# A change to a kernel

A Trainium2 kernel in raw Bass. Each change is traced through the code before it is run; then its result is given, and at the end why.

## The inputs

From the reference program:

~~~python
kernel_name = 'mk_gps_d1_gnn_r8_a1f707'
~~~

The reference program's inputs, by name, type and shape:

~~~text
x: float32 [1250, 512]
src: int32 [40000]
dst: int32 [40000]
edge_attr_20: float32 [40000, 20]
edge_attr_3: float32 [40000, 3]
edge_weight: float32 [40000]
L0_gnn_W_in2f_s: float32 [128, 128]
L0_gnn_W_in2f_v: float32 [128, 128]
L0_gnn_Wf1: float32 [20, 128]
L0_gnn_bf1: float32 [128]
L0_gnn_Wf2: float32 [128, 768]
L0_gnn_bf2: float32 [768]
L0_gnn_W1_s: float32 [256, 128]
L0_gnn_W1_v: float32 [256, 128]
L0_gnn_W2_s: float32 [128, 128]
L0_gnn_W2_v: float32 [128, 128]
L0_mix_Wq: float32 [512, 512]
L0_mix_bq: float32 [512]
L0_mix_Wk: float32 [512, 512]
L0_mix_bk: float32 [512]
L0_mix_Wv: float32 [512, 512]
L0_mix_bv: float32 [512]
L0_mix_Wo: float32 [512, 512]
L0_mix_bo: float32 [512]
L0_mix_gamma: float32 [512]
L0_mix_beta: float32 [512]
L0_ffn_router_w: float32 [8, 512]
L0_ffn_w_gate: float32 [8, 512, 1024]
L0_ffn_w_up: float32 [8, 512, 1024]
L0_ffn_w_down: float32 [8, 1024, 512]
~~~

## The kernel

This version passes the check below. Parts that the changes do not touch are left out, as marked.

~~~python
from contextlib import ExitStack
import concourse.bass as bass
from concourse import mybir
import numpy as np
F32 = mybir.dt.float32
BF16 = mybir.dt.bfloat16
I32 = mybir.dt.int32
U32 = mybir.dt.uint32
ALU = mybir.AluOpType
ACT = mybir.ActivationFunctionType
AX = mybir.AxisListType
P = 128
N, D = 1250, 512
NC_, CR = 10, 125
DJ = D // P
E = 40000
EP, EC = 125, 320
assert EP * EC == E
EF = E // P
ELAST = E - EF * P
EK = EF + 1
assert 0 < ELAST < P and EK <= EC
QC = 4
NQ = -(-EK // QC)
FG = 4
GC = FG * QC
NF = -(-NQ // FG)
W = 32
NG = -(-N // P)
TS = P // W
NB = NG * TS
assert N <= W * NB
DIV_S = 16
DIV_M = -(-2 ** DIV_S // NB)
assert N * DIV_M < 2 ** 24 and all((n * DIV_M) >> DIV_S == n // NB for n in range(N))
NS = 6 * TS
PASS_S, PASS_M = 16, 10923
MAXIT = -(-(E // P + 1 + NG) * TS // NS)
MINIT = -(-E // (P * NS))
SMAX = (MAXIT + 1) * NS // TS
assert all((x * PASS_M) >> PASS_S == x // (NS // TS) for x in range(SMAX + NS)) and SMAX * PASS_M < 2 ** 24
SCOLS = -(-SMAX // P)
ZB = 3
SC = 16
R = 20
REC = 32
RC, RONE, RY = 20, 21, 24
RO, RDST, RECW = P, 2 * P, 2 * P + 4
NT = E // P + 1 + NB + 1
GR = 16
GT = P // GR
ZG = -(-(NB + 1) * GT // P)
ZR = NB * GR // P
ZI = ZG + ZR
H = 8
EX, HID = 8, 1024
HM = HID // P
BLK = 128
NBLK = 2 * N // BLK + EX
# ... lines 60 to 62 left out
EPS = 1e-5
COLS = [(0, 500), (500, 500), (1000, 250)]
BIG = 3.0e38
C_ID, C_TRI, C_IOTA = 0, P, 2 * P
C_REV = C_IOTA + NB
C_ONE = C_REV + EX
C_TILE = C_ONE + P
C_RANK = C_TILE + SCOLS
NKEEP = C_RANK + P
C_TRI2 = NKEEP
C_PICK = C_TRI2 + P
C_REACH = C_PICK + ZI * NB
C_SPARE = C_REACH + ZI
C_OWN = C_SPARE + ZI
C_SEL = C_OWN + ZI
C_COL = C_SEL + NB
C_DUMP = C_COL + P + NB - 1
NCONST = C_DUMP + NBLK + 1
# ... lines 81 to 108 left out
    def __init__(self, eng, sem):
        self.eng, self.sem, self.n = eng, sem, 0
    def __call__(self, ins):
        self.n += 1
        ins.then_inc(self.sem, 1)
        self.eng.wait_ge(self.sem, self.n)
def gps_layer(nc, t, out):
    ctx = ExitStack()
    with ctx:
        def sb(name, shape, dt=F32):
            return ctx.enter_context(nc.sbuf_tensor(name, shape, dt))
        def sem(name):
            return ctx.enter_context(nc.semaphore(name))
        table = nc.dram_tensor("node_table", (N, D), F32, kind="Internal").ap()
        edge_list = nc.dram_tensor("edge_list", ((NT + ZG * GR + ZR) * P, RECW), F32, kind="Internal").ap()
        z_rows = nc.dram_tensor("z_rows", (N + P, D), F32, kind="Internal").ap()
        slot_list = nc.dram_tensor("slot_list", ((NBLK + 1) * BLK, 2), F32, kind="Internal").ap()
        acc = nc.dram_tensor("out_sums", (N + P, D), F32, kind="Internal").ap()
        psum = ctx.enter_context(nc.psum_tensor("psum", [P, 8 * 512], F32))
# ... lines 128 to 152 left out
        def wait_alone(eng, s, value):
            eng.wait_ge(s, value)
            eng.sem_inc(passed, 1)
# ... lines 156 to 161 left out
        with ExitStack() as inner:
            def sbi(name, shape, dt=F32):
                return inner.enter_context(nc.sbuf_tensor(name, shape, dt))
# ... lines 165 to 242 left out
            QS = [(m, n0, nn) for m in range(DJ) for n0, nn in COLS]
            HP = bank[6:8]
            CC, MM = 64, 5
            PB, TQ = (bank[0], bank[1], bank[2], bank[4]), bank[3]
            TAB = (bank[0], bank[1], bank[2], bank[4], bank[5])
            RING = len(PB)
            POS_AT = {u: range((u - 1) * 4, u * 4) for u in range(1, 11)}
            STAT_AT = {2: (0, 1), 3: (2, 3), 4: (4, 5), 5: (6, 7), 6: (8, 9)}
            ROOT_AT = 7
            NORM_AT = {8: (0, 1), 9: (2, 3), 10: (4, 5), 11: (6, 7), 12: (8, 9)}
            SORT_AT = 17
            TURN_AT = {11 + c: c for c in range(NC_)}
            TURN_END = 11 + NC_
            TABS_AT = TURN_END + 2
            K_AT = {TURN_END + 3 + 2 * c: c for c in range(NC_)}
            V_AT = {TURN_END + 4 + 2 * c: c for c in range(NC_)}
            KV_END = TURN_END + 2 * NC_ + 3
            Q_AT = {KV_END + 1 + i: i for i in range(len(QS))}
            HEAD_AT = {KV_END + 1 + len(QS) + 2 * c: c for c in range(NC_)}
            PROJ_AT = {u + 1: c for u, c in HEAD_AT.items()}
            PROJ_END = max(PROJ_AT) + 1
            CLEAR_AT = {3 + 2 * d: d for d in range(ZG)}
            KEYS_IN, ZEROS_OUT, QUERIES_IN = 6, 8, 16
            assert PROJ_END <= NQ
            with nc.Block() as block:
                @block.sync
                def _(sp):
# ... lines 270 to 278 left out
                    def edges(g):
                        c0, n_ = g * GC, min(GC, EF - g * GC)
                        sp.dma_start(raw[:, g % 2, 0:n_, :], rows_[0:P * EF, :].rearrange("(p t) r -> p t r", t=EF)[:, c0:c0 + n_, :]).then_inc(raw_in[g % 2], 16)
                        if c0 + n_ == EF:
                            sp.dma_start(raw[:ELAST, g % 2, n_, :], rows_[P * EF:E, :]).then_inc(raw_in[g % 2], 16)
# ... lines 284 to 297 left out
                    for u in range(NQ):
# ... lines 299 to 309 left out
                        if u == ZEROS_OUT:
                            sp.wait_ge(quad_mm, u)
                            sp.dma_start(z_rows[N:N + P, :], zeros[:, 0:D]).then_inc(zeros_out, 16)
                            sp.dma_start(acc[N:N + P, :], zeros[:, 0:D]).then_inc(zeros_out, 16)
                            sp.wait_ge(dump_made, 1)
                            sp.dma_start(slot_list.rearrange("(p b) o -> p (b o)", p=P), dump[:].rearrange("p b o -> p (b o)")).then_inc(zeros_out, 16)
                        if u == QUERIES_IN:
                            sp.wait_ge(quad_mm, u)
# ... lines 318 to 337 left out
                @block.gpsimd
                def _(pool):
                    nc.gpsimd.memset(half[:], 0.5)
                    nc.gpsimd.memset(wf1[:], 0.0).then_inc(wf1_clear, 1)
                    nc.gpsimd.memset(zeros, 0.0).then_inc(zeros_made, 1)
                    pool.wait_ge(zero_idx, 1)
                    pool.wait_ge(zeros_made, 1)
                    def clear_rows(d):
                        src_, dst_ = (zeros, edge_list.rearrange("(g a) r -> g (a r)", a=GR)) if d < ZG else (zeros[:, 0:RECW], edge_list)
                        nc.gpsimd.indirect_dma_start(out=dst_, out_offset=bass.IndirectOffsetOnAxis(ap=zero_at[:, d:d + 1].bitcast(U32), axis=0),
                                                     in_=src_, in_offset=None).then_inc(zeroed, 16)
                    for d in range(ZG, ZI):
                        clear_rows(d)
                    for u in range(NQ):
                        if u == 0:
                            pool.wait_ge(placed_cols, 1)
                        if u == CC // QC:
                            pool.wait_ge(placed_cols, 2)
                        pool.wait_ge(x_read, u + 1)
                        for j in range(min(QC, EK - u * QC)):
                            c = u * QC + j
                            n_ = P if c < EF else ELAST
                            nc.gpsimd.indirect_dma_start(
                                out=edge_list, out_offset=bass.IndirectOffsetOnAxis(ap=place[:n_, c:c + 1].bitcast(U32), axis=0),
                                in_=rec[:n_, u % 3, j, :], in_offset=None).then_inc(placed[u % 3], 16)
                        if u in CLEAR_AT:
                            clear_rows(CLEAR_AT[u])
                @block.tensor
                def _(pe):
# ... lines 367 to 383 left out
                    def position(n_, b, c0, c1):
                        if n_ >= RING:
                            pe.wait_ge(pos_read, n_ - RING + 1)
                        nc.tensor.matmul(PB[n_ % RING][:, 0:c1 - c0], tri_b[:], member[:, b, c0:c1], start=True, stop=False)
                        nc.tensor.matmul(PB[n_ % RING][:, 0:c1 - c0], sel_b[:, b:b + 1].to_broadcast([P, P]), base[:, c0:c1],
                                         start=False, stop=True).then_inc(pos_mm, 1)
                    def turn_x(c):
                        pe.wait_ge(mean_s, c + 1)
# ... lines 392 to 533 left out
                    def lengths(g):
                        act.wait_ge(sq_done, g + 1)
                        alink(nc.scalar.activation(rn[:, g % 2, :], rn[:, g % 2, :], ACT.Ln))
                        nc.scalar.activation(rn[:, g % 2, :], rn[:, g % 2, :], ACT.Exp, scale=-0.5).then_inc(inv_len, 1)
# ... lines 538 to 564 left out
                    def copy_table(c):
                        act.wait_ge(table_mm, c + 1)
                        if c >= 2:
                            act.wait_ge(table_out[c % 2], 16 * (c // 2))
                        nc.scalar.mul(tab[:CR, c % 2, :], bank[2][:CR, :], float(P) ** -0.5).then_inc(table_copied, 1)
# ... lines 570 to 594 left out
                    def root(c):
                        r = rstd[:CR, c:c + 1]
                        act.wait_ge(mvar, c + 1)
                        alink(nc.scalar.activation(r, r, ACT.Ln))
                        nc.scalar.activation(r, r, ACT.Exp, scale=-0.5).then_inc(mroot, 1)
# ... lines 600 to 674 left out
                    def position(n_, b, c0, c1):
                        dve.wait_ge(pos_mm, n_ + 1)
                        if n_ >= 2:
                            dve.wait_ge(pos_read, n_ - 1)
                        nc.vector.copy_predicated(place_f[:, n_ % 2, c0:c1], member[:, b, c0:c1].bitcast(mybir.dt.uint16),
                                                  PB[n_ % RING][:, 0:c1 - c0]).then_inc(pos_read, 1)
# ... lines 681 to 723 left out
                    def keys(c):
                        dve.wait_ge(k_mm, c + 1)
                        nc.vector.tensor_tensor(kt_[:CR, c % 2, :], bank[c % 2][:CR, :], rows[:CR, 0, :], ALU.add).then_inc(k_biased, 1)
                    def constants_in(c):
                        dve.wait_ge(table_mm, NC_)
                        nc.vector.tensor_tensor(xn[:CR, c, :], xn[:CR, c, :], rows[:CR, 2, :], ALU.add).then_inc(added_in, 1)
                        nc.vector.tensor_tensor(xrow[:CR, c, :], xrow[:CR, c, :], rows[:CR, 4, :], ALU.add).then_inc(added_in, 1)
# ... lines 731 to 748 left out
                    def query_bias(i):
                        m, n0, nn = QS[i]
                        dve.wait_ge(q_mm, i + 1)
                        nc.vector.tensor_scalar(qT[:, m, n0:n0 + nn], bank[i % 2][:, 0:nn], bq[:, m:m + 1], None, ALU.add).then_inc(q_biased, 1)
                    def query_rows(i):
                        m, n0, nn = QS[i]
                        q = qT[:, m, n0:n0 + nn]
                        dve.wait_ge(q_exp, i + 1)
                        nc.vector.scalar_tensor_tensor(q, q, 0.0, qe[:, i % 2, 0:nn], ALU.max, ALU.add).then_inc(q_rows, 1)
# ... lines 758 to 785 left out
                    def mixed(c):
                        yy = y[:CR, c % 2, :]
                        dve.wait_ge(mroot, c + 1)
                        link(nc.vector.tensor_scalar(yy, yy, mv[:CR, c, 0:1], rstd[:CR, c:c + 1], ALU.subtract, ALU.mult))
                        link(nc.vector.tensor_tensor(yy, yy, rows[:CR, 3, :], ALU.mult))
                        link(nc.vector.tensor_tensor(xrow[:CR, c, :], xrow[:CR, c, :], yy, ALU.add))
# ... lines 792 to 904 left out
        halves = [w_ctx.enter_context(nc.sbuf_tensor(n_, [P, max(3 * DJ * HID, NG * 8 * P)], F32)) for n_ in ("shared0", "shared")]
# ... lines 906 to 912 left out
        with ExitStack() as agg_ctx:
            agg = shared[:, 0:NG * 8 * P].rearrange("p (g c) -> p g c", g=NG)
            with ExitStack() as edge_ctx:
                def sbe(name, shape, dt=F32):
                    return edge_ctx.enter_context(nc.sbuf_tensor(name, shape, dt))
                NU = NS // TS
                G = 8
                LEAD = 3
# ... lines 921 to 928 left out
                WP, TP = bank[0:4], bank[4:6]
                SUMS = psum[:, 6 * 512:8 * 512]
                def offsets(eng, groups):
                    return {(g, j): eng.value_load(perm[0:1, g * TS + j:g * TS + j + 1], min_val=0, max_val=NB - 1) for g in groups for j in range(TS)}
                BY_ACT = 3
                at_a, at_v = {}, {}
                def n_passes(eng):
                    return eng.value_load(passes[0:1, 0:1], min_val=MINIT, max_val=MAXIT)
                with nc.Block() as block:
                    @block.sync
                    def _(sp):
                        n = n_passes(sp)
                        def load(u, st, read):
                            tiles = [sp.value_load(st_tile[0:1, j, bass.ds(st, 1)], min_val=0, max_val=NT - 1) for j in range(TS)]
                            if read is not None:
                                wait_alone(sp, summed, read)
                            for j in range(TS):
                                sp.dma_start(er[:, u, j, :], edge_list[bass.ds(tiles[j] * P, P), :]).then_inc(rec_in[u], 16)
                        sp.wait_ge(zeroed, 16 * ZI)
                        for i in range(3):
                            sp.wait_ge(placed[i], 16 * sum(min(QC, EK - u * QC) for u in range(i, NQ, 3)))
                        for u in range(NU - 1):
                            load(u, u, None)
                        with sp.Fori(0, n) as it:
                            for u in range(NU):
                                load((u + NU - 1) % NU, it * NU + (u + NU - 1), it * NU + (u + 2))
                    @block.gpsimd
                    def _(pool):
                        n = n_passes(pool)
                        def gather(k):
                            ix = er[:, k // TS, k % TS, RDST:RDST + 1].bitcast(U32)
                            nc.gpsimd.indirect_dma_start(out=gat[:, k % G, :], out_offset=None, in_=table,
                                                         in_offset=bass.IndirectOffsetOnAxis(ap=ix, axis=0)).then_inc(gathered[k % G], 16)
                        for k in range(G - 1):
                            if k % TS == 0:
                                pool.wait_ge(rec_in[k // TS], 16 * TS)
                            gather(k)
                        with pool.Fori(0, n) as it:
                            for k in range(NS):
                                k7 = k + G - 1
                                if k7 % TS == 0:
                                    wait_alone(pool, rec_in[(k7 // TS) % NU], it * (16 * TS) + 16 * TS * (1 + k7 // NS))
                                wait_alone(pool, made, it * (2 * NS) + (2 * k + 1))
                                gather(k7 % NS)
                    @block.scalar
                    def _(act):
                        n = n_passes(act)
                        def copy_hidden(u, st):
                            act.wait_ge(turned_h, st + 1)
                            act.wait_ge(w_mm, st * TS + TS)
                            nc.scalar.copy(hT[:, u % 2, :], TP[u % 2][:]).then_inc(h_done, 1)
                        def seed(k, q):
                            if not (isinstance(q, int) and q < TS):
                                act.wait_ge(made, q * 2 - 2 * (TS - 1))
                            nc.scalar.copy(WP[k % TS][:], bias[:]).then_inc(seeded, 1)
                        def store_sums(st):
                            b = act.value_load(st_group[0:1, bass.ds(st, 1)], min_val=0, max_val=NG - 1)
                            act.wait_ge(summed, st + 3)
                            act.wait_ge(sums_read, st + 1)
                            nc.scalar.copy(agg[:, bass.ds(b, 1), :].rearrange("p b c -> p (b c)"), SUMS).then_inc(sums_read, 1)
                        act.sem_inc(sums_read, 1)
                        at_a.update(offsets(act, range(NG)))
                        act.wait_ge(opened, 1)
                        for k in range(TS):
                            seed(k, k)
                        for st in range(2):
                            copy_hidden(st, st)
                        for k in range(TS, TS + LEAD):
                            seed(k, k)
                        with act.Fori(0, n) as it:
                            for u in range(NU):
                                for j in range(TS):
                                    k = u * TS + j + LEAD
                                    seed(k, it * NS + (k + TS))
                                    if j == 1:
                                        copy_hidden(u, it * NU + (u + 2))
                                store_sums(it * NU + u)
                    @block.vector
                    def _(dve):
                        n = n_passes(dve)
                        def messages(k, q, st, landed):
                            m, w, g = msg[:, k % (2 * TS)], WP[k % TS], gat[:, k % G, :]
                            dve.wait_ge(w_mm, q + (2 * TS + 1))
                            dve.wait_ge(gathered[k % G], landed)
                            dve.wait_ge(summed, st + 1)
                            nc.vector.tensor_tensor(m[:, 0:8:7, :], g[:, 0:P].unsqueeze(1).to_broadcast([P, 2, P]),
                                                    w[:, 0:2 * P].rearrange("p (a f) -> p a f", a=2), ALU.mult).then_inc(made, 1)
                            nc.vector.tensor_tensor(m[:, 1:7, :].rearrange("p (a i) f -> p a i f", a=2),
                                                    g[:, P:D].rearrange("p (i f) -> p i f", i=3).unsqueeze(1).to_broadcast([P, 2, 3, P]),
                                                    w[:, 2 * P:4 * P].rearrange("p (a f) -> p a f", a=2).unsqueeze(2).to_broadcast([P, 2, 3, P]),
                                                    ALU.mult).then_inc(made, 1)
                        nc.vector.memset(msg[:, 0, 0:4, :], 0.0).then_inc(msg_clear, 1)
                        at_v.update(offsets(dve, range(BY_ACT, NG)))
                        dve.wait_ge(opened, 1)
                        for k in range(LEAD):
                            messages(k, k, 0, 16)
                        with dve.Fori(0, n) as it:
                            for k in range(NS):
                                kl = k + LEAD
                                messages(kl % NS, it * NS + kl, it * NU + kl // TS, it * (16 * NS // G) + 16 * (1 + kl // G))
                    @block.tensor
                    def _(pe):
                        n = n_passes(pe)
                        def turn_hidden(u, st, landed):
                            pe.wait_ge(rec_in[u], landed)
                            for j in range(TS):
                                ins = nc.tensor.transpose(TP[u % 2][:, j * P:(j + 1) * P], er[:, u, j, 0:P], ident)
                            ins.then_inc(turned_h, 1)
                        def filters(k):
                            nc.tensor.matmul(WP[k % TS][:], hT[:, (k // TS) % 2, (k % TS) * P:(k % TS + 1) * P], wf2[:],
                                             start=False, stop=True, skip_group_check=True).then_inc(w_mm, 1)
                        def sums(u, st):
                            pe.wait_ge(made, st * (2 * TS) + 2 * TS)
                            pe.wait_ge(sums_read, st + 1)
                            for j in range(TS):
                                nc.tensor.matmul(SUMS[j * W:(j + 1) * W, 0:4 * P], er[:, u, j, RO:RO + W],
                                                 msg[:, (u % 2) * TS + j, 0:4, :].rearrange("p c f -> p (c f)"),
                                                 start=False, stop=True, skip_group_check=True)
                            for v in range(1, 4):
                                for j in range(TS):
                                    ins = nc.tensor.matmul(SUMS[j * W:(j + 1) * W, 4 * P:8 * P].rearrange("w (c f) -> w c f", f=P)[:, 0:v + 1:v, :],
                                                           er[:, u, j, RO + v * W:RO + (v + 1) * W],
                                                           msg[:, (u % 2) * TS + j, 3 + v:8:4 - v, :],
                                                           start=False, stop=(v == 3), skip_group_check=True)
                            ins.then_inc(summed, 1)
                        pe.sem_inc(w_mm, 2 * TS)
                        pe.sem_inc(summed, 2)
                        for k in range(TS):
                            nc.tensor.matmul(WP[k][:], ident, wf2[:], start=True, stop=True)
                        pe.wait_ge(msg_clear, 1)
                        for k in range(2):
                            ins = nc.tensor.matmul(SUMS[:, k * 4 * P:(k + 1) * 4 * P], ident, msg[:, 0, 0:4, :].rearrange("p c f -> p (c f)"),
                                                   start=True, stop=True)
                        ins.then_inc(opened, 1)
                        for st in range(2):
                            turn_hidden(st, st, 16 * TS)
                        pe.wait_ge(h_done, 1)
                        pe.wait_ge(seeded, LEAD)
                        for k in range(LEAD):
                            filters(k)
                        with pe.Fori(0, n) as it:
                            for u in range(NU):
                                st = it * NU + u
                                pe.wait_ge(seeded, st * TS + TS)
                                filters(u * TS + LEAD)
                                pe.wait_ge(h_done, st + 2)
                                pe.wait_ge(seeded, st * TS + (TS + LEAD))
                                for k in range(LEAD):
                                    filters((u + 1) * TS + k)
                                turn_hidden((u + 2) % NU, st + 2, it * (16 * TS) + 16 * TS * (1 + (u + 2) // NU))
                                sums(u, st)
            aggT = agg_ctx.enter_context(nc.sbuf_tensor("aggT", [P, 8, NG * P], F32))
            agg_turned, placed_a, placed_b, placed_c, w_scaled, parted = (sem(n_) for n_ in (
                "sums_turned", "sums_placed_a", "sums_placed_b", "sums_placed_c", "node_weights", "groups_parted"))
            with nc.Block() as block:
                def place_sums(copy, at, i, g, half_, done):
                    src = bank[i % 4 * 2 + half_][:].rearrange("p (c j w) -> p c w j", c=4, j=TS)
                    for j in range(TS):
                        ins = copy(aggT[:].rearrange("p c (w b) -> p c w b", b=NB)[:, half_ * 4:half_ * 4 + 4, :, bass.ds(at[g, j], 1)], src[:, :, :, j:j + 1])
                    ins.then_inc(done, 1)
                @block.sync
                def _(sp):
                    n = n_passes(sp)
                    for u in range(NU):
                        wait_alone(sp, rec_in[u], n * (16 * TS) + (16 * TS if u < NU - 1 else 0))
                    for k in range(G):
                        wait_alone(sp, gathered[k], n * (16 * NS // G) + (16 if k < G - 1 else 0))
                    for w, view, nj in w_views:
                        sp.dma_start(w[0], view[:, 0:nj, :]).then_inc(w_in_s[0], 16)
                @block.vector
                def _(dve):
                    a, b = float(2 * P) ** -0.5, float(P) ** -0.5
                    def part(g):
                        nc.vector.tensor_tensor(agg[:, g, :], agg[:, g, :], agg[:, g - 1, :], ALU.subtract).then_inc(parted, 1)
                    part(NG - 1)
                    part(NG - 2)
                    for i, g in enumerate(reversed(range(NG))):
                        if g - 2 >= 1:
                            part(g - 2)
                        if g >= BY_ACT:
                            dve.wait_ge(agg_turned, i + 1)
                            place_sums(nc.vector.tensor_copy, at_v, i, g, 1, placed_b)
                    nc.vector.tensor_scalar(w1[:, 0, :], w1[:, 0, :], Y0 * a, None, ALU.mult)
                    nc.vector.tensor_scalar(w1[:, 1, :], w1[:, 1, :], a / float(np.sqrt(3.0)), None, ALU.mult)
                    nc.vector.tensor_scalar(w1[:, 2, :], w1[:, 2, :], a, None, ALU.mult)
                    nc.vector.tensor_scalar(w1[:, 3, :], w1[:, 3, :], Y0 * a, None, ALU.mult)
                    nc.vector.tensor_scalar(w2[:], w2[:], b, None, ALU.mult).then_inc(w_scaled, 1)
                @block.tensor
                def _(pe):
                    for i, g in enumerate(reversed(range(NG))):
                        pe.wait_ge(parted, min(i + 1, NG - 1))
                        if i >= 4:
                            pe.wait_ge(placed_a, i - 3)
                            pe.wait_ge(placed_b, i - 3)
                        for c in range(8):
                            ins = nc.tensor.transpose(psum[:, (i % 4) * 1024 + c * P:(i % 4) * 1024 + (c + 1) * P], agg[:, g, c * P:(c + 1) * P], ident)
                        ins.then_inc(agg_turned, 1)
                @block.scalar
                def _(act):
                    for i, g in enumerate(reversed(range(NG))):
                        act.wait_ge(agg_turned, i + 1)
                        place_sums(nc.scalar.copy, at_a, i, g, 0, placed_a)
                        if g < BY_ACT:
                            place_sums(nc.scalar.copy, at_a, i, g, 1, placed_c)
            with ExitStack() as node_ctx:
                def sbn(name, shape, dt=F32):
                    return node_ctx.enter_context(nc.sbuf_tensor(name, shape, dt))
# ... lines 1136 to 1140 left out
                RT = [P, NC_, EX]
# ... lines 1142 to 1160 left out
                OUTS = 4
                REACH = [(n0 + nn) // CR for n0, nn in COLS]
                AT = 3
                with nc.Block() as block:
                    @block.sync
                    def _(sp):
                        sp.dma_start(tok[:CR, :], t["token_cols"]).then_inc(tok_in, 16)
                        for w, view, nj in w_views:
                            sp.dma_start(w[1], view[:, nj:2 * nj, :]).then_inc(w_in_s[1], 16)
                        for c in range(NC_):
                            sp.wait_ge(x2_done, c + 1)
                            sp.dma_start(acc[c * CR:(c + 1) * CR, :], xrow[:CR, c, :]).then_inc(acc_in, 16)
                            sp.wait_ge(z_done, c + 1)
                            sp.dma_start(z_rows[c * CR:(c + 1) * CR, :], z[:CR, c % ZB, :]).then_inc(z_out[c % ZB], 16)
                        for u in range(ZB):
                            sp.wait_ge(z_out[u], 16 * len(range(u, NC_, ZB)))
                        sp.wait_ge(acc_in, 16 * NC_)
                    @block.tensor
                    def _(pe):
                        def layer(k):
                            n0, nn = COLS[k]
                            for o in range(OUTS):
                                n_ = k * OUTS + o
                                if n_ >= 2:
                                    pe.wait_ge(n_copied, n_ - 1)
                                a0, a1 = (0, 4) if o == 0 else (4 + o, o)
                                w0 = 0 if o == 0 else 2
                                nc.tensor.matmul(bank[n_ % 2][:, 0:nn], w1[:, w0, :], aggT[:, a0, n0:n0 + nn], start=True, stop=False)
                                nc.tensor.matmul(bank[n_ % 2][:, 0:nn], w1[:, w0 + 1, :], aggT[:, a1, n0:n0 + nn], start=False,
                                                 stop=True).then_inc(n_mm, 1)
                        def second_layer(c):
                            k = next(i for i, r in enumerate(REACH) if c < r)
                            pe.wait_ge(n_copied, (k + 1) * OUTS)
                            pe.wait_ge(s_done, k + 1)
                            if c >= 2:
                                pe.wait_ge(x2_done, c - 1)
                            for o in range(4):
                                lhs = sT[:, c * CR:(c + 1) * CR] if o == 0 else vT[:, o - 1, c * CR:(c + 1) * CR]
                                ins = nc.tensor.matmul(bank[2 + c % 2][:CR, o * P:(o + 1) * P], lhs, w2[:, min(o, 1), :], start=True, stop=True)
                            ins.then_inc(g_mm, 1)
                        def turn(c):
                            pe.wait_ge(z_done, c + 1)
                            if c >= 2:
                                pe.wait_ge(z_turned, c - 1)
                            for j in range(DJ):
                                ins = nc.tensor.transpose(bank[4 + c % 2][:, j * CR:(j + 1) * CR], z[:CR, c % ZB, j * P:(j + 1) * P],
                                                          const[:CR, C_ID:C_ID + CR])
                            ins.then_inc(z_turn, 1)
                        def logits(c):
                            pe.wait_ge(z_turned, c + 1)
                            for j in range(DJ):
                                ins = nc.tensor.matmul(bank[6][:CR, c * EX:(c + 1) * EX], zc[:, c % 2 * DJ + j, :], routw[:, j, :],
                                                       start=(j == 0), stop=(j == DJ - 1))
                            ins.then_inc(l_mm, 1)
                        layer(0)
                        second_layer(0)
                        second_layer(1)
                        layer(1)
                        for c in range(NC_ + 2):
                            if c + 2 < NC_:
                                second_layer(c + 2)
                            if 1 <= c <= NC_:
                                turn(c - 1)
                            if c >= 2:
                                logits(c - 2)
                            if c == AT:
                                layer(2)
                        pe.wait_ge(m_done, 1)
                        by_e = mtot[:CR].rearrange("p c e -> p e c")
                        nc.tensor.matmul(bank[5][:, 0:NC_ * EX], const[:CR, C_ONE:C_ONE + P], by_e, start=True, stop=True).then_inc(p_mm2, 1)
                        nc.tensor.matmul(bank[7][:CR, 0:NC_ * EX], const[:CR, C_TRI:C_TRI + CR], by_e, start=True, stop=True).then_inc(p_mm2, 1)
                    @block.scalar
                    def _(act):
                        nc.scalar.preload_act_table_set("natural_log_exp_and_others")
                        def layer(k):
                            n0, nn = COLS[k]
                            for o in range(OUTS):
                                n_ = k * OUTS + o
                                act.wait_ge(n_mm, n_ + 1)
                                ps = bank[n_ % 2][:, 0:nn]
                                if o:
                                    nc.scalar.copy(vT[:, o - 1, n0:n0 + nn], ps).then_inc(n_copied, 1)
                                    continue
                                if k:
                                    act.wait_ge(s_done, k)
                                l = s_l[:, 0:nn]
                                nc.scalar.activation(s_r[:, 0:nn], ps, ACT.Relu)
                                nc.scalar.activation(l, ps, ACT.Abs).then_inc(n_copied, 1)
                                act.wait_ge(n_copied, n_ + 1)
                                nc.scalar.activation(l, l, ACT.Exp, scale=-1.0).then_inc(s_step, 1)
                                act.wait_ge(s_step, k + 1)
                                nc.scalar.activation(l, l, ACT.Ln, bias=1.0).then_inc(s_soft, 1)
                        def copy_turned(c):
                            act.wait_ge(z_turn, c + 1)
                            if c >= 2:
                                act.wait_ge(l_mm, c - 1)
                            nc.scalar.copy(zc[:, c % 2 * DJ:(c % 2 + 1) * DJ, :], bank[4 + c % 2][:, 0:DJ * CR].rearrange("p (j n) -> p j n", j=DJ)).then_inc(z_turned, 1)
                        layer(0)
                        layer(1)
                        def root(c):
                            act.wait_ge(nvar, c + 1)
                            nc.scalar.activation(rstd[:CR, c:c + 1], rstd[:CR, c:c + 1], ACT.Ln).then_inc(nlog, 1)
                            act.wait_ge(nlog, c + 1)
                            nc.scalar.activation(rstd[:CR, c:c + 1], rstd[:CR, c:c + 1], ACT.Exp, scale=-0.5).then_inc(nroot, 1)
                        root(0)
                        for c in range(NC_):
                            if c + 1 < NC_:
                                root(c + 1)
                            if c >= 1:
                                copy_turned(c - 1)
                            if c == AT:
                                layer(2)
                        copy_turned(NC_ - 1)
                        act.wait_ge(d_done, 1)
                        nc.scalar.activation(dd[:CR, :], dd[:CR, :], ACT.Exp).then_inc(e_done, 1)
                    @block.vector
                    def _(dve):
# ... lines 1278 to 1287 left out
                        def soft(k):
                            n0, nn = COLS[k]
                            dve.wait_ge(s_soft, k + 1)
                            nc.vector.scalar_tensor_tensor(sT[:, n0:n0 + nn], s_r[:, 0:nn], LOG2, s_l[:, 0:nn],
                                                           ALU.subtract, ALU.add).then_inc(s_done, 1)
# ... lines 1293 to 1320 left out
                        R_ = [CR, NC_, EX]
# ... lines 1322 to 1336 left out
                        link(nc.vector.tensor_tensor(cnt_f[:], before[:, NC_:NC_ * EX + 1:NC_], before[:, 0:NC_ * EX:NC_], ALU.subtract))
                        link(nc.vector.tensor_scalar(cnt_i[:], cnt_f[:], 1.0, float(BLK - 1), ALU.max, ALU.add))
                        link(nc.vector.tensor_scalar(cnt_i[:], cnt_i[:], BLK.bit_length() - 1, None, ALU.arith_shift_right))
                        link(nc.vector.tensor_copy(cnt_f[:], cnt_i[:]))
                        link(nc.vector.tensor_tensor_scan(start_f[:, 1:], cnt_f[:], zero80[:, 0:EX], 0.0, ALU.add, ALU.max))
                        link(nc.vector.scalar_tensor_tensor(off_e[:], start_f[:, 0:EX], float(BLK), before[:, 0:NC_ * EX:NC_], ALU.mult, ALU.subtract))
                        nc.vector.tensor_copy(starts[:], start_f[0:1, :])
                        dve.wait_ge(p_mm2, 2)
                        by_c = lambda a: a.rearrange("p (e c) -> p c e", c=NC_)
                        link(nc.vector.tensor_tensor(pos[:CR], by_c(bank[7][:CR, 0:NC_ * EX]), by_c(before[:CR, 0:NC_ * EX]), ALU.add))
                        link(nc.vector.tensor_tensor(pos[:CR], pos[:CR], off_e[:CR, :].unsqueeze(1).to_broadcast(R_), ALU.add))
# ... lines 1348 to 1352 left out
                        link(nc.vector.reciprocal(pair[:CR, 0, :, 1], mx[:CR]))
                        link(nc.vector.tensor_tensor(pair[:CR, 1, :, 1], dd[:CR], pair[:CR, 0, :, 1], ALU.mult))
        with ExitStack() as inner:
            def sbi(name, shape, dt=F32):
                return inner.enter_context(nc.sbuf_tensor(name, shape, dt))
            ids = sbi("ids", [P, 2])
            to = sbi("to", [P, 2])
            first_ids = sbi("first_ids", [P, 2], I32)
            near = sbi("near", [P, 2, NC_])
            rank_in = sbi("rank_in", [P, 2, NC_])
            pick = sbi("pick", [P, 2, NC_, P], BF16)
            zb = sbi("zb", [P, D])
            zT = sbi("zT", [P, DJ, BLK])
            zN = sbi("zN", [P, DJ, BLK])
            sg = sbi("sg", [P, 4, BLK])
            hid = sbi("hid", [P, HM, BLK])
            yo = sbi("yo", [P, D])
            yraw = sbi("yraw", [P, D])
            ids_in, z_in, turned, zt_done, gu_mm, silu_done, hid_slots, y_mm, y_bank, y_out = (sem(n_) for n_ in (
                "ids_loaded", "tokens_gathered", "tokens_turned", "tokens_copied", "gate_up_mm", "silu_done", "hidden_slots",
                "down_mm", "down_bank", "down_added"))
            LISTED = 16 * 2 * NC_
            GATE_AT, TURN_M = 5, 3
            gated = sem("gated")
            picked_s, ids_mm, ids_found, to_in, stored = (sem(n_) for n_ in (
                "first_tokens_picked", "first_tokens_mm", "first_tokens_found", "targets_loaded", "stored"))
            echain = sem("expert_chain")
            with nc.Block() as block:
                GU = bank[1:3]
                def n_blocks(eng):
                    return eng.value_load(starts[0:1, EX:EX + 1], min_val=EX, max_val=NBLK)
                @block.sync
                def _(sp):
                    with sp.Fori(0, EX // 2 - 1) as e2:
                        for u in range(2):
                            end = sp.value_load(starts[0:1, bass.ds(e2 * 2 + (u + 1), 1)], min_val=1, max_val=NBLK)
                            wait_alone(sp, y_mm, end)
                            for w, view, nj in w_views:
                                sp.dma_start(w[u][:, :, :], view[:, bass.ds((e2 * 2 + (u + 2)) * nj, nj), :]).then_inc(w_in_s[u], 16)
                @block.gpsimd
                def _(pool):
                    nb = n_blocks(pool)
                    pool.sem_inc(turned, 1)
                    def enter(n0, n1):
                        for n_ in range(n0, n1):
                            k, c = n_ // NC_, n_ % NC_
                            nc.gpsimd.indirect_dma_start(
                                out=slot_list, out_offset=bass.IndirectOffsetOnAxis(ap=slots[:CR, k, c:c + 1].bitcast(U32), axis=0),
                                in_=pair[:CR, k, c, :], in_offset=None).then_inc(y_out, 16)
                    def gather(ix):
                        nc.gpsimd.indirect_dma_start(out=zb[:], out_offset=None, in_=z_rows,
                                                     in_offset=bass.IndirectOffsetOnAxis(ap=ix.bitcast(U32), axis=0)).then_inc(z_in, 16)
                    def give(waited):
                        wait_alone(pool, gated, waited)
                        nc.gpsimd.indirect_dma_start(out=acc, out_offset=bass.IndirectOffsetOnAxis(ap=to[:, 0:1].bitcast(U32), axis=0),
                                                     in_=yo[:], in_offset=None, compute_op=ALU.add).then_inc(y_out, 16)
                    enter(0, 2)
                    pool.wait_ge(ids_found, 1)
                    gather(first_ids[:, 0:1])
                    enter(2, 6)
                    pool.wait_ge(ids_found, 2)
                    pool.wait_ge(turned, 2)
                    gather(first_ids[:, 1:2])
                    enter(6, 2 * NC_)
                    pool.wait_ge(y_out, LISTED)
                    with pool.Fori(2, nb + 1) as b:
                        wait_alone(pool, turned, b + 1)
                        pool.dma_start(ids[:], slot_list[bass.ds(b * BLK, BLK), :]).then_inc(ids_in, 16)
                        wait_alone(pool, y_out, b * 16 + (LISTED - 32))
                        pool.dma_start(to[:], slot_list[bass.ds(b * BLK - 2 * BLK, BLK), :]).then_inc(to_in, 16)
                        wait_alone(pool, ids_in, b * 16 - 16)
                        gather(ids[:, 0:1])
                        wait_alone(pool, to_in, b * 16 - 16)
                        give(b)
                    wait_alone(pool, y_out, nb * 16 + (LISTED - 16))
                    pool.dma_start(to[:], slot_list[bass.ds(nb * BLK - BLK, BLK), :]).then_inc(to_in, 16)
                    wait_alone(pool, to_in, nb * 16)
                    give(nb + 1)
                @block.tensor
                def _(pe):
                    def first_tokens(n_):
                        for c in range(NC_):
                            if c % (NC_ // 2) == 0:
                                pe.wait_ge(picked_s, 2 * n_ + 1 + c // (NC_ // 2))
                            for k in range(2):
                                ins = nc.tensor.matmul(bank[5 + n_][:, 0:1], pick[:CR, n_, c, :], tok_b[:CR, c, k:k + 1],
                                                       start=(c == 0 and k == 0), stop=(c == NC_ - 1 and k == 1))
                        ins.then_inc(ids_mm, 1)
                    first_tokens(0)
                    first_tokens(1)
                    with pe.Fori(0, EX // 2) as e2:
                        for u in range(2):
                            first = pe.value_load(starts[0:1, bass.ds(e2 * 2 + u, 1)], min_val=0, max_val=NBLK)
                            end = pe.value_load(starts[0:1, bass.ds(e2 * 2 + (u + 1), 1)], min_val=1, max_val=NBLK)
                            wait_alone(pe, w_in_s[u], e2 * 48 + 48)
                            with pe.Fori(first, end) as b:
                                pe.wait_ge(zt_done, b + 1)
                                def down(m):
                                    pe.wait_ge(hid_slots, b * HM + (m + 3))
                                    if m == 0:
                                        pe.wait_ge(y_bank, b + 1)
                                    ins = nc.tensor.matmul(bank[4][:], hid[:, m, :], wdown[u][:, m, :], start=(m == 0), stop=(m == HM - 1))
                                    if m == HM - 1:
                                        ins.then_inc(y_mm, 1)
                                for m in range(HM):
                                    pe.wait_ge(hid_slots, b * HM + (m + 1))
                                    for w, o in ((wgate, 0), (wup, BLK)):
                                        for j in range(DJ):
                                            ins = nc.tensor.matmul(GU[m % 2][:, o:o + BLK], w[u][:, j, m * P:(m + 1) * P], zT[:, j, :],
                                                                   start=(j == 0), stop=(j == DJ - 1))
                                    ins.then_inc(gu_mm, 1)
                                    if m >= 2:
                                        down(m - 2)
                                for m in (HM - 2, HM - 1):
                                    down(m)
                @block.scalar
                def _(act):
                    nb = n_blocks(act)
                    nc.scalar.activation(rstd[:CR, :], rstd[:CR, :], ACT.Silu)
                    act.sem_inc(y_bank, 1)
                    act.sem_inc(gated, 1)
                    with act.Fori(0, nb) as b:
                        for m in range(HM):
                            act.wait_ge(gu_mm, b * HM + (m + 1))
                            nc.scalar.activation(sg[:, m % 4, :], GU[m % 2][:, 0:BLK], ACT.Silu).then_inc(silu_done, 1)
                        act.wait_ge(y_mm, b + 1)
                        act.wait_ge(gated, b + 1)
                        nc.scalar.copy(yraw[:], bank[4][:]).then_inc(y_bank, 1)
                    wait_alone(act, y_out, nb * 16 + LISTED)
                    flat = lambda a: a.rearrange("n d -> (n d)").rearrange("(a b) -> a b", a=80)
                    act.dma_start(flat(out), flat(acc[0:N, :])).then_inc(stored, 16)
                    act.wait_ge(stored, 16)
                @block.vector
                def _(dve):
                    nb = n_blocks(dve)
                    dve.sem_inc(hid_slots, 2)
                    def copy_turned(blocks):
                        dve.wait_ge(turned, blocks)
                        nc.vector.tensor_copy(zT[:], zN[:]).then_inc(zt_done, 1)
                    def turn(landed):
                        dve.wait_ge(z_in, landed)
                        for i in range(BLK // W):
                            for q in range(P // W):
                                ins = nc.vector.transpose(zN[q * W:(q + 1) * W, :, i * W:(i + 1) * W],
                                                          zb[i * W:(i + 1) * W, :].rearrange("t (j p) -> t j p", j=DJ)[:, :, q * W:(q + 1) * W])
                        ins.then_inc(turned, 1)
                    def picks(n_):
                        for h_ in range(2):
                            c0, c1 = h_ * NC_ // 2, (h_ + 1) * NC_ // 2
                            R_ = [CR, c1 - c0, P]
                            nc.vector.tensor_tensor(pick[:CR, n_, c0:c1, :], const[:CR, C_RANK:C_RANK + P].unsqueeze(1).to_broadcast(R_),
                                                    rank_in[:CR, n_, c0:c1].unsqueeze(2).to_broadcast(R_), ALU.is_equal).then_inc(picked_s, 1)
                    def in_block(n_):
                        link(nc.vector.scalar_tensor_tensor(near[:CR], slot_f[:CR], float(BLK), slot_f[:CR], ALU.is_le, ALU.mult))
                        link(nc.vector.tensor_tensor(rank_in[:CR, n_], near[:CR, 0], near[:CR, 1], ALU.add))
                    link = Chain(dve, echain)
                    link(nc.vector.tensor_scalar(slot_f[:CR], slot_f[:CR], 1.0, None, ALU.add))
                    in_block(0)
                    picks(0)
                    link(nc.vector.tensor_scalar(slot_f[:CR], slot_f[:CR], -float(BLK), 0.0, ALU.add, ALU.max))
                    in_block(1)
                    picks(1)
                    for n_ in range(2):
                        dve.wait_ge(ids_mm, n_ + 1)
                        nc.vector.tensor_copy(first_ids[:, n_:n_ + 1], bank[5 + n_][:, 0:1]).then_inc(ids_found, 1)
                    turn(16)
                    copy_turned(2)
                    def gate(b):
                        dve.wait_ge(y_bank, b + 2)
                        dve.wait_ge(y_out, b * 16 + LISTED)
                        dve.wait_ge(to_in, b * 16 + 16)
                        nc.vector.tensor_scalar(yo[:], yraw[:], to[:, 1:2], None, ALU.mult).then_inc(gated, 1)
                    def block_(b, last):
                        for m in range(HM):
                            if m == HM - 1:
                                dve.wait_ge(gu_mm, b * HM + HM)
                                copy_turned(b + 3)
                            if m == TURN_M:
                                turn(b * 16 + 32)
                            if m == GATE_AT and last is not None:
                                gate(last)
                            dve.wait_ge(silu_done, b * HM + (m + 1))
                            nc.vector.tensor_tensor(hid[:, m, :], sg[:, m % 4, :], GU[m % 2][:, BLK:2 * BLK], ALU.mult).then_inc(hid_slots, 1)
                    block_(0, None)
                    with dve.Fori(1, nb) as b:
                        block_(b, b - 1)
                    gate(nb - 1)
def _by_component(w):
    return np.ascontiguousarray(np.stack([w[:P]] + [w[P + i::3] for i in range(3)], axis=1))
def kernel(**inputs):
    import concourse.bacc as bacc
    from concourse.bass_utils import run_bass_kernel_spmd
    a = {k: np.asarray(v) for k, v in inputs.items()}
    f32 = a["edge_weight"].dtype
    records = np.concatenate([a["edge_attr_20"], a["edge_weight"][:, None], np.zeros((E, 3), f32), a["edge_attr_3"],
                              np.zeros((E, REC - RY - 3), f32)], axis=1)
    four = lambda w: np.ascontiguousarray(np.stack([w[:, 0, :, 0], w[:, 1, :, 0], w[:, 1, :, 1], w[:, 0, :, 1]], axis=1).reshape(w.shape[0], D))
    host = {
        "consts": constants(), "x": a["x"], "records": records.reshape(EP, EC, REC),
        "src": a["src"].reshape(EP, EC), "dst": a["dst"].reshape(EP, EC),
        "token_cols": np.ascontiguousarray(np.arange(N, dtype=np.int32).reshape(NC_, CR).T),
        "bf1": a["L0_gnn_bf1"].reshape(P, 1), "bf2": four(a["L0_gnn_bf2"][:4 * P].reshape(1, 2, P, 2)),
        "wf2": four(a["L0_gnn_Wf2"][:, :4 * P].reshape(P, 2, P, 2)),
        "w1s": np.ascontiguousarray(a["L0_gnn_W1_s"].reshape(P, 2, P)), "w1v": np.ascontiguousarray(a["L0_gnn_W1_v"].reshape(P, 2, P)),
        "routw": np.ascontiguousarray(a["L0_ffn_router_w"].T.reshape(DJ, P, EX).transpose(1, 0, 2)),
        "wq": _by_component(a["L0_mix_Wq"]), "wk": _by_component(a["L0_mix_Wk"]), "wv": _by_component(a["L0_mix_Wv"]),
        "wo": np.ascontiguousarray(a["L0_mix_Wo"].reshape(DJ, P, D).transpose(1, 0, 2)),
        "bq": np.ascontiguousarray(a["L0_mix_bq"].reshape(DJ, P).T),
    }
    for n in ("bk", "bv", "bo", "gamma", "beta"):
        host[n] = a["L0_mix_" + n].reshape(1, D)
    for n in ("L0_gnn_W_in2f_s", "L0_gnn_W_in2f_v", "L0_gnn_Wf1", "L0_gnn_W2_s", "L0_gnn_W2_v",
              "L0_ffn_w_gate", "L0_ffn_w_up", "L0_ffn_w_down"):
        host[n] = a[n]
    nc = bacc.Bacc("TRN2", target_bir_lowering=False, num_devices=1)
    arrays, aps = {}, {}
    for n, v in host.items():
        v = np.ascontiguousarray(v)
        arrays[f"in_{n}"] = v
        aps[n] = nc.dram_tensor(f"in_{n}", v.shape, mybir.dt.from_np(v.dtype), kind="ExternalInput").ap()
    out = nc.dram_tensor("out_x", (N, D), F32, kind="ExternalOutput").ap()
    gps_layer(nc, aps, out)
    r = run_bass_kernel_spmd(nc, [arrays], core_ids=[0])
    return r.results[0]["out_x"]
~~~

## The check

Each version is built for the chip and then run in the instruction-level simulator with its race detector on. The run must end, and the outputs must be finite and agree with the reference within bounds. A version can fail by a data race, a semaphore race, a deadlock, NaN or inf, wrong values, a read of memory that it has not written, or a refusal by the build. The simulator fills memory that was never written with NaN and refuses most reads of bytes that still belong to an earlier tile.

## Change 1, to the kernel above

~~~diff
--- before.py
+++ after.py
@@ -1368,6 +1368,8 @@
             hid = sbi("hid", [P, HM, BLK])
             yo = sbi("yo", [P, D])
             yraw = sbi("yraw", [P, D])
+            sums_in = sbi("sums_in", [P, D])
+            last_in, last_out = sem("last_sums_loaded"), sem("last_rows_out")
             ids_in, z_in, turned, zt_done, gu_mm, silu_done, hid_slots, y_mm, y_bank, y_out = (sem(n_) for n_ in (
                 "ids_loaded", "tokens_gathered", "tokens_turned", "tokens_copied", "gate_up_mm", "silu_done", "hidden_slots",
                 "down_mm", "down_bank", "down_added"))
@@ -1389,6 +1391,11 @@
                             wait_alone(sp, y_mm, end)
                             for w, view, nj in w_views:
                                 sp.dma_start(w[u][:, :, :], view[:, bass.ds((e2 * 2 + (u + 2)) * nj, nj), :]).then_inc(w_in_s[u], 16)
+                    nb = n_blocks(sp)
+                    wait_alone(sp, y_out, nb * 16 + (LISTED - 16))
+                    flat = lambda a: a.rearrange("n d -> (n d)").rearrange("(a b) -> a b", a=80)
+                    sp.dma_start(flat(out), flat(acc[0:N, :])).then_inc(stored, 16)
+                    sp.wait_ge(stored, 16)
                 @block.gpsimd
                 def _(pool):
                     nb = n_blocks(pool)
@@ -1424,10 +1431,17 @@
                         gather(ids[:, 0:1])
                         wait_alone(pool, to_in, b * 16 - 16)
                         give(b)
+                    wait_alone(pool, gated, nb)
+                    pool.dma_start(to[:], slot_list[bass.ds(nb * BLK - BLK, BLK), :]).then_inc(to_in, 16)
                     wait_alone(pool, y_out, nb * 16 + (LISTED - 16))
-                    pool.dma_start(to[:], slot_list[bass.ds(nb * BLK - BLK, BLK), :]).then_inc(to_in, 16)
                     wait_alone(pool, to_in, nb * 16)
-                    give(nb + 1)
+                    nc.gpsimd.indirect_dma_start(out=sums_in[:], out_offset=None, in_=acc,
+                                                 in_offset=bass.IndirectOffsetOnAxis(ap=to[:, 0:1].bitcast(U32), axis=0)).then_inc(last_in, 16)
+                    wait_alone(pool, gated, nb + 1)
+                    pool.wait_ge(stored, 16)
+                    nc.gpsimd.indirect_dma_start(out=out, out_offset=bass.IndirectOffsetOnAxis(ap=to[:, 0:1].bitcast(U32), axis=0),
+                                                 in_=yo[:], in_offset=None, bounds_check=N - 1, oob_is_err=False).then_inc(last_out, 16)
+                    pool.wait_ge(last_out, 16)
                 @block.tensor
                 def _(pe):
                     def first_tokens(n_):
@@ -1478,10 +1492,6 @@
                         act.wait_ge(y_mm, b + 1)
                         act.wait_ge(gated, b + 1)
                         nc.scalar.copy(yraw[:], bank[4][:]).then_inc(y_bank, 1)
-                    wait_alone(act, y_out, nb * 16 + LISTED)
-                    flat = lambda a: a.rearrange("n d -> (n d)").rearrange("(a b) -> a b", a=80)
-                    act.dma_start(flat(out), flat(acc[0:N, :])).then_inc(stored, 16)
-                    act.wait_ge(stored, 16)
                 @block.vector
                 def _(dve):
                     nb = n_blocks(dve)
@@ -1536,7 +1546,9 @@
                     block_(0, None)
                     with dve.Fori(1, nb) as b:
                         block_(b, b - 1)
-                    gate(nb - 1)
+                    dve.wait_ge(y_bank, nb + 1)
+                    dve.wait_ge(last_in, 16)
+                    nc.vector.scalar_tensor_tensor(yo[:], yraw[:], to[:, 1:2], sums_in[:], ALU.mult, ALU.add).then_inc(gated, 1)
 def _by_component(w):
     return np.ascontiguousarray(np.stack([w[:P]] + [w[P + i::3] for i in range(3)], axis=1))
 def kernel(**inputs):
~~~

### Trace

1. The diff, hunk by hunk.
 - Allocation: adds `sums_in` [P, D] F32 (2 KiB a partition) and semaphores `last_in`, `last_out`.
 - sync: after the weight loop, loads `nb`, waits `y_out` at nb*16 + LISTED-16, copies `acc[0:N]` to `out` (`stored`).
 - gpsimd tail: waits `gated` at nb, loads the last `to`, then waits `y_out` and `to_in`. It gathers `acc` into `sums_in` (`last_in`), waits `gated` nb+1 and `stored`, and scatters `yo` into `out` with a bounds check (`last_out`).
 - scalar: the final copy and its waits go.
 - vector: `gate(nb - 1)` becomes `yo = yraw*to[:,1] + sums_in`, after `y_bank` nb+1 and `last_in` 16.

2. `sums_in`. It is 2048 bytes a partition in a phase whose full total cannot be formed from the printed lines, because the outer buffers are partly left out. Growth is small, so no sum is made. Its only writer is the new gather. Its only reader is the new vector op, behind `dve.wait_ge(last_in, 16)`. The gather names all 128 rows, so no row is left unwritten.

3. sync counts. LISTED = 16*2*10 = 320. `enter` gives 20 scatters, hence 320. `give(b)` runs for b = 2..nb, which is nb-1 calls. The maximum of `y_out` is now 320 + 16(nb-1) = nb*16 + 304. The sync wait is for exactly that. With nb = 8 it is 432 on both sides. The wait is for the maximum, so no partial mixture of DMA increments can meet it. All contributions of blocks 0..nb-2 are in `acc` when the copy starts. Does a removed wait go with the scalar copy? Its old value nb*16+LISTED would now never be reached, but the wait is removed too.

4. Could sync be late and hang pool? The sync loop runs EX//2-1 = 3 trips of two `y_mm` waits, for expert ends 1 to 6. These depend on TensorE, which depends on vector and pool loop work, not on pool's tail. Pool's tail waits on `stored`, which needs only `y_out` from the loop. No cycle appears there.

5. Vector end. `y_bank` gets 1 from `act.sem_inc` plus nb copies, so nb+1 is its last value and `yraw` holds block nb-1. `gated` gets 1 + (nb-1) gates + 1 = nb+1, which pool waits for. Scalar's last trip waits `gated` nb, supplied by `gate(nb-2)` in `block_(nb-1, nb-2)`. That gate waits `y_bank` nb, supplied by scalar's trip nb-2. Nothing circular: the gather waits only for loop gives and `to`, vector waits for the gather, pool waits for vector.

6. Is `yo` overwritten under the last loop scatter? `give(nb)` reads `yo`. The new op waits `last_in`, whose gather was issued after `wait_alone(pool, y_out, nb*16 + (LISTED - 16))`. That value includes `give(nb)`, so this read is finished. The new operands are three SBUF tensors and a [P,1] scalar, a legal form; all start at partition 0, so the quadrant warning of the Trainium skill's VectorE page does not bite.

7. Values. A token in block nb-1 has its first sum in `acc` plus any earlier expert's part; the gather takes it after all earlier gives. The whole copy puts the incomplete row in `out`; the scatter replaces it after `pool.wait_ge(stored, 16)`. Padding rows, if they point at N..N+P-1, are inside `acc`, which has N+P rows, and `bounds_check=N - 1, oob_is_err=False` drops them at `out`. The fill of `dump` is left out. The gather and the sync copy both only read `acc`.

8. The moved `to` load. Who still uses the old `to`? There are two users of block nb-2's `to`: `gate(nb-2)` reads column 1, and `give(nb)` uses `to[:, 0:1]` as its scatter offsets.
 - Column 1: `gated` at nb means 1 + (nb-1) gates, so `gate(nb-2)` is complete. That half is closed.
 - Column 0: `give(nb)` itself starts with `wait_alone(pool, gated, waited)`, waited = nb. The tail's new wait for nb was therefore already met before the scatter was issued. It orders nothing after the scatter.

9. Run with nb = 8. Trip b = 8: the wait for `y_out` 416 covers gives 2..7; `to` is loaded for block 6; `to_in` 112; `give(8)` waits `gated` 8 and issues the scatter using `to[:,0:1]`. It brings `y_out` to 432 on completion. Next, `wait_alone(pool, gated, 8)` passes at once and `pool.dma_start(to[:], ...)` for block 7 is issued. The `y_out` 432 wait now comes after the load. Before the change that wait stood between the two.

10. Does anything else order them? Both are on the Pool queue. The Trainium skill's DMA page says that two DMAs through the same engine are not ordered, and that the completion semaphore is the ordering an author has. A counter-suspicion: the Q7 cores compute descriptors in software, so the offsets may have been consumed when the scatter's descriptors are made, before the load's bytes land. The Trainium skill does not say when an indirect DMA has finished reading its offsets, so this cannot close the access.

11. Compare a middle trip, b = 5. `wait_alone(pool, y_out, b * 16 + (LISTED - 32))` gives 368 = 320 + 3*16, gives 2, 3 and 4 done. It stands directly before the `to` load, so there every use of `to` as offsets is complete before an overwrite. The tail alone lacks that. All 128 rows of column 0 are both scattered through and rewritten.

12. Weighing. Counts, waits, `yo`, `sums_in` and the final row replacement close. The one open pair is the offsets read of `give(nb)` against the write of the last `to` load, unordered on every run, since its nearest wait was already satisfied. The reservation is that offsets may be taken at issue, in which case nothing fails. The forecast is that the race detector reports `to`.

Verdict before the run: it fails with a data race (chance of passing: 36 in 100).

### Result

The version failed with a data race.

~~~text
RaceCondition: Single-core race (core 0)
WRITE(to) without proper synchronization with prior op READ(to) that updates down_added to 672, but this WRITE only waited on down_added >= 656. The current op is SDMA packets on SWDGE queue 0 (qPoolDynamic) engines 0,1,2,3,4,5,6,7,8,9,10,11,12,13,14,15 (#774 on engine 0).
Prior Instruction I-9380 :  PL DMACopy out=[dt.float32@out_sums_set:[[512, 1378], [1, 512]]] in=[dt.float32@yo_set:[[512, 128], [1, 512]], dt.uint32@to_set:[[2, 128], [1, 1]], R[Pool_last_index_9378]] queue=qPoolDynamic mode=Copy oob_is_err=True cce_op=AluOpType.add single_packet=False ant_dge_precooked=False  update:S[down_added]+=16
Current Instruction I-9395 :  PL DMACopy out=[dt.float32@to_set:[[2, 128], [1, 2]], R64[Pool_bcreg0_lo:Pool_bcreg0_hi]] in=[dt.float32@slot_list_set:R[Pool_tmp_9393][[2, 128], [1, 2]], R64[Pool_bcreg0_lo:Pool_bcreg0_hi]] queue=qPoolDynamic mode=Copy oob_is_err=True cce_op=AluOpType.bypass single_packet=False ant_dge_precooked=False  update:S[targets_loaded]+=16
~~~

## Trying a fix

Step 8 found it, on column 0 of `to`. At nb = 23, `give(nb)` brings `down_added` (`y_out`) to 23*16 + 304 = 672; the moved load waited only for 656. The wait for 672 must precede the load, since `gated` says nothing about the scatter's completion.

~~~diff
--- before.py
+++ after.py
@@ -1433,6 +1433,6 @@
                         give(b)
                     wait_alone(pool, gated, nb)
+                    wait_alone(pool, y_out, nb * 16 + (LISTED - 16))
                     pool.dma_start(to[:], slot_list[bass.ds(nb * BLK - BLK, BLK), :]).then_inc(to_in, 16)
-                    wait_alone(pool, y_out, nb * 16 + (LISTED - 16))
                     wait_alone(pool, to_in, nb * 16)
                     nc.gpsimd.indirect_dma_start(out=sums_in[:], out_offset=None, in_=acc,
~~~

At 672 every scatter through the old `to` has completed, so its offsets are no longer read when the load writes. No count changes, and the awaited value comes from `give(nb)`, which precedes the tail, so no cycle forms. What remains is what the first report hid: the gather from `acc`, the new `yo`, and the bounded scatter into `out`. Their waits close on paper; dropping padding rows rests on the left-out fill of `dump`. A pass is likely. Chance of passing: 88 in 100.

The patched version passed the check.

The run confirms that with the `y_out` wait back in front of the `to` load the whole kernel passes, in the simulator and not on a chip. The patch cures the fault. It gives up the overlap of that load with the last loop scatter, while the gather, the replaced rows and the early copy stay. `wait_alone(pool, gated, nb)` remains but is redundant, since `give(nb)` already met it. That padding rows are dropped rests on a left-out fill.

## Why change 1 failed

Unless something else orders the refill after the DMA's reads, a buffer that holds an indirect DMA's offsets may be refilled only after that DMA's full completion count has been waited for. The rule comes from the message; the Trainium skill's DMA page agrees that nothing orders DMAs across the 16 engines except the completion semaphore. Before the change, the `y_out` wait directly in front of the last load protected it.

Whether a chip would scatter through overwritten offsets is not settled here.

The trace in hindsight. Steps 8 and 9 decided it, and their counts hold. Step 10 rightly refused to close the pair on offsets being consumed at issue; the result shows that the checker counts them as read until the scatter completes. Its ground is loose: within one queue of one engine a later write does come after an earlier read. The message names SDMA packets only for the current op, though, and none for the prior read of the offsets, so that order does not close this pair. Step 7 left the fill of `dump` open, and the patched version passes with that scheme kept. The trace named no second fault, and the run showed none.

To carry over. When a load that refills an indirect DMA's offset buffer is moved ahead of a wait, check that a wait on that DMA's own full completion count still precedes it; a semaphore count that was already met before that DMA was issued orders nothing after it.
